# Start and end of a two-layer graph kernel reworked: first layer norm in four parts inside the block loop, split loads, eight-bank score setup, paired final products, buffers shared with the exponent ring

A Trainium2 kernel in raw Bass, reviewed for correctness before it was run.

## The reference

~~~python
import numpy as np
import jax
import jax.numpy as jnp
def _softmax(x, axis=-1):
    return jax.nn.softmax(x, axis=axis)
def _gelu(x):
    return jax.nn.gelu(x, approximate=True)
def _silu(x):
    return jax.nn.silu(x)
def _sigmoid(x):
    return jax.nn.sigmoid(x)
def _layernorm(x, axis=-1, eps=1e-05):
    m = jnp.mean(x, axis=axis, keepdims=True)
    v = jnp.var(x, axis=axis, keepdims=True)
    return (x - m) / jnp.sqrt(v + eps)
def _scatter_add(tgt, idx, src, axis=0):
    return tgt.at[idx].add(src)
def _segment_sum(src, seg, n):
    return jax.ops.segment_sum(src, seg, n)
kernel_name = 'mk_adj_preln_d2_adj_r2_8cb5dd'
def setup_inputs(seed: int=0):
    np.random.seed(seed)
    _w = jnp.asarray
    def _rec_inputs():
        import jax
        import jax.numpy as jnp
        _gk = jax.random.key(seed)
        x = -9.806e-05 + 1 * jax.random.normal(jax.random.fold_in(_gk, 1), (4096, 64), jnp.float32)
        _a = jax.random.bernoulli(jax.random.fold_in(_gk, 2), 0.00390625, (4096, 4096))
        _a = jnp.logical_or(_a, jnp.swapaxes(_a, -1, -2))
        _a = jnp.logical_or(_a, jnp.eye(4096, dtype=bool))
        adj = _a.astype(jnp.int32)
        return (x, adj)
    x, adj = _rec_inputs()
    def _L0_gnn_setup():
        import jax, jax.numpy as jnp
        import numpy as np
        ALPHA = 0.2
        NEG_BIG = -9000000000000000.0
        key = jax.random.key(seed)
        k1, k2, k3, k4, k5 = jax.random.split(key, 5)
        N, M, F_in, F_out = (4096, 4096, 64, 64)
        item_embs = jax.random.normal(k1, (N, F_in), dtype=jnp.float32)
        entity_embs = jax.random.normal(k2, (M, F_in), dtype=jnp.float32)
        adj = jax.random.randint(k3, (N, M), 0, 2, dtype=jnp.int32)
        W = jax.random.normal(k4, (F_in, F_out), dtype=jnp.float32)
        a = jax.random.normal(k5, (2 * F_out, 1), dtype=jnp.float32)
        return {'item_embs': item_embs, 'entity_embs': entity_embs, 'adj': adj, 'W': W, 'a': a}
    _L0_gnn_all = _L0_gnn_setup()
    _L0_gnn_in = {k: v for k, v in _L0_gnn_all.items() if k in ('entity_embs', 'W', 'a')}
    del _L0_gnn_all
    def _L1_gnn_setup():
        import jax, jax.numpy as jnp
        import numpy as np
        N = 8192
        D = 64
        key = jax.random.key(seed)
        k1, k2, k3 = jax.random.split(key, 3)
        x = jax.random.normal(k1, (N, D), dtype=jnp.float32)
        adj_mat = jax.random.randint(k2, (N, N), 0, 2, dtype=jnp.int32)
        U = jax.random.normal(k3, (D, D), dtype=jnp.float32)
        return {'x': x, 'adj_mat': adj_mat, 'U': U}
    _L1_gnn_all = _L1_gnn_setup()
    _L1_gnn_in = {k: v for k, v in _L1_gnn_all.items() if k in ('U',)}
    del _L1_gnn_all
    return {'x': x, 'adj': adj, 'L0_gnn_entity_embs': _L0_gnn_in['entity_embs'], 'L0_gnn_W': _L0_gnn_in['W'], 'L0_gnn_a': _L0_gnn_in['a'], 'L1_gnn_U': _L1_gnn_in['U']}
def reference(x, adj, L0_gnn_entity_embs, L0_gnn_W, L0_gnn_a, L1_gnn_U):
    import jax
    import jax.numpy as jnp
    def _L0_gnn_ref(item_embs, entity_embs, adj, W, a):
        import jax, jax.numpy as jnp
        import numpy as np
        ALPHA = 0.2
        NEG_BIG = -9000000000000000.0
        F_out = W.shape[1]
        Wh = item_embs @ W
        We = entity_embs @ W
        a1 = a[:F_out, 0]
        a2 = a[F_out:, 0]
        scores = (Wh @ a1)[:, None] + (We @ a2)[None, :]
        e = jnp.where(scores > 0, scores, ALPHA * scores)
        e = jnp.where(adj > 0, e, NEG_BIG)
        attention = jax.nn.softmax(e, axis=1)
        entity_emb_weighted = attention @ entity_embs
        h_prime = entity_emb_weighted + item_embs
        return jax.nn.elu(h_prime)
    def _L1_gnn_ref(x, adj_mat, U):
        import jax, jax.numpy as jnp
        import numpy as np
        N = 8192
        D = 64
        a = adj_mat.astype(x.dtype)
        deg = a.sum(axis=0)
        agg = jnp.einsum('ji,jd->id', a, x)
        out = jax.nn.relu(agg @ U.T / deg[:, None])
        return out
    h = jnp.maximum(_layernorm(x, axis=-1), 0.0)
    x = x + _L0_gnn_ref(h, L0_gnn_entity_embs, adj, L0_gnn_W, L0_gnn_a)
    h = jnp.maximum(_layernorm(x, axis=-1), 0.0)
    x = x + _L1_gnn_ref(h, adj, L1_gnn_U)
    return x
_drawn_inputs = setup_inputs
def setup_inputs(seed=0):
    import zlib
    import numpy as np
    out = dict(_drawn_inputs(seed))
    spreads = {}
    factors = {}
    for name, (base, spread) in spreads.items():
        noise = np.random.default_rng([zlib.crc32(name.encode()), seed]).standard_normal(out[name].shape)
        drawn = base * np.exp(spread * noise) if base else spread * noise
        out[name] = jnp.asarray(drawn.astype(out[name].dtype))
    for name, factor in factors.items():
        out[name] = (out[name] * factor).astype(out[name].dtype)
    return out
~~~

## The kernel before

This version passed the check below.

~~~python
from contextlib import ExitStack
import concourse.bass as bass
from concourse import mybir
def graph_layers_kernel(nc: bass.Bass, x, adj, V, W, a, U, out):
    fp32, fp16, bf16 = mybir.dt.float32, mybir.dt.float16, mybir.dt.bfloat16
    ALU = mybir.AluOpType
    ACT = mybir.ActivationFunctionType
    AX = mybir.AxisListType
    P = 128
    N, D = x.shape
    M = V.shape[0]
    NB = N // P
    NC = M // P
    G = 4
    NG = NC // G
    E = D + 1
    CB = 512 // E
    NSUM = -(-NB // CB)
    CLOSE, GATHER = 3, 4
    UNROLL = 6
    LOOPS = (NB - GATHER) // UNROLL
    AHEAD = 2
    BODY = NB - AHEAD - LOOPS * UNROLL
    SLOPE = 0.2
    MASKED = -float(2 ** 53)
    EPS = 1e-5
    H2SCALE = 4096.0
    QUARTER = M // 4
    ADJ_SLOTS, W_SLOTS, PT_SLOTS, T_BANKS = 6, 3, 4, 2
    EXP_AT, ELU_AT = (0, 2, 4, 6), 3
    STORES = 4
    LN1_VAR = 6
    adj_blocks = adj.rearrange("(k p) m -> p k m", p=P)
    x_view = x.rearrange("(k p) d -> p k d", p=P)
    v_view = V.rearrange("(c p) d -> p c d", p=P)
    out_view = out.rearrange("(k p) d -> p k d", p=P)
    ctx = ExitStack()
    with ctx:
        def sb(name, shape, dt=fp32):
            return ctx.enter_context(nc.sbuf_tensor(name, shape, dt))
        def sem(name):
            return ctx.enter_context(nc.semaphore(name))
        adj_ring = [sb(f"adj{i}", [P, M], bf16) for i in range(ADJ_SLOTS)]
        w = [sb(f"w{i}", [P, M]) for i in range(W_SLOTS)]
        mask = sb("mask", [P, M], bf16)
        t_row = sb("t_row", [P, M])
        t_low = sb("t_low", [P, M])
        pt = sb("pt", [P, PT_SLOTS, G * P])
        ident = sb("ident", [P, P])
        x_sb = sb("x_sb", [P, NB, D])
        h1 = sb("h1", [P, NB, D])
        x1 = sb("x1", [P, NB, D])
        ve = sb("ve", [P, NC, E])
        vt = sb("vt", [D, 2, G * P])
        work = w[2][:, 0:NB * D].rearrange("p (k d) -> p k d", d=D)
        w_sb = sb("w_sb", [D, D])
        u_sb = sb("u_sb", [D, D])
        a_sb = sb("a_sb", [D, 2])
        a_rep = sb("a_rep", [D, 2, P])
        wt = sb("wt", [D, D])
        ut = sb("ut", [D, D])
        wa1_row = sb("wa1_row", [P, D])
        wa2_rep = sb("wa2_rep", [D, P])
        s_col = sb("s_col", [P, NB])
        s_high = sb("s_high", [P, NB])
        mean1 = sb("mean1", [P, NB])
        var1 = sb("var1", [P, NB])
        root1 = sb("root1", [P, NB])
        rstd1 = sb("rstd1", [P, NB])
        tmp1 = sb("tmp1", [P, NB])
        w_max = sb("w_max", [P, 1])
        neg_max = sb("neg_max", [P, 2])
        rden = sb("rden", [P, 1])
        hp = sb("hp", [P, D])
        x1_now = sb("x1_now", [P, D])
        hp_low = sb("hp_low", [P, D])
        hp_exp = sb("hp_exp", [P, D])
        hp_pos = sb("hp_pos", [P, D])
        elu = sb("elu", [P, D])
        stats = sb("stats", [P, 6])
        mv = sb("mv", [P, 2])
        var_eps = sb("var_eps", [P, 1])
        rstd2 = sb("rstd2", [P, 2])
        minus_half = sb("minus_half", [P, 1])
        h2s = sb("h2s", [P, D])
        h2c = sb("h2c", [P, D])
        h2hi = sb("h2hi", [P, 2, E], fp16)
        h2lo = sb("h2lo", [P, 2, D], fp16)
        rdeg = sb("rdeg", [P, NB])
        agg = work
        aggt = sb("aggt", [D, 2, G * P])
        fin = h1
        sums = [ctx.enter_context(nc.psum_tensor(f"sums{i}", [P, 512], fp32)) for i in range(NSUM)]
        tb = [ctx.enter_context(nc.psum_tensor(f"tb{i}", [P, 512], fp32)) for i in range(T_BANKS)]
        att = ctx.enter_context(nc.psum_tensor("att", [P, 512], fp32))
        adj_in = [sem(f"adj_in{i}") for i in range(ADJ_SLOTS)]
        small_in, v_in, x_in, out_stored = sem("small_in"), sem("v_in"), sem("x_in"), sem("out_stored")
        consts = sem("consts")
        a_repeated = sem("a_repeated")
        wu_turned = sem("wu_turned")
        wu_copied = sem("wu_copied")
        wa_made = sem("wa_made")
        wa_copied = sem("wa_copied")
        v_turned = sem("v_turned")
        v_copied = sem("v_copied")
        t_made = sem("t_made")
        t_copied = sem("t_copied")
        t_low_done = sem("t_low_done")
        ln1 = sem("ln1")
        root_done = sem("root_done")
        s_done = sem("s_done")
        mask_done = sem("mask_done")
        leaky_done = sem("leaky_done")
        w_done = sem("w_done")
        max_neg = sem("max_neg")
        exp_w = sem("exp_w")
        transposed = sem("transposed")
        weights = sem("weights")
        attended = sem("attended")
        rden_done = sem("rden_done")
        hp_done = sem("hp_done")
        low_done = sem("low_done")
        pos_done = sem("pos_done")
        exp_done = sem("exp_done")
        sum_done = sem("sum_done")
        elu_done = sem("elu_done")
        x1_done = sem("x1_done")
        x1_kept = sem("x1_kept")
        stats_done = sem("stats_done")
        mv_done = sem("mv_done")
        eps_done = sem("eps_done")
        pow_done = sem("pow_done")
        rstd_done = sem("rstd_done")
        norm_done = sem("norm_done")
        relu_done = sem("relu_done")
        hi_done = sem("hi_done")
        lo_done = sem("lo_done")
        gathered = sem("gathered")
        rdeg_done = sem("rdeg_done")
        agg_done = sem("agg_done")
        agg_turned = sem("agg_turned")
        aggt_copied = sem("aggt_copied")
        product_done = sem("product_done")
        fin_done = sem("fin_done")
        block = ctx.enter_context(nc.Block())
        def run_steps(engine, step):
            for k in range(BODY):
                step(k, k, 0)
            with engine.Fori(0, LOOPS) as it:
                for u in range(UNROLL):
                    step(it * UNROLL + (BODY + u), BODY + u, it)
            for k in range(BODY + LOOPS * UNROLL, NB + GATHER):
                step(k, k, 0)
        def wait_all(engine, ready, *pairs):
            for _, value in pairs:
                if not isinstance(value, int):
                    engine.compute_val(value)
            engine.wait_ge(*ready)
            for semaphore, value in pairs:
                engine.wait_ge(semaphore, value)
        def live(s, lag):
            return lag <= s < NB + lag
        def at(tensor, q):
            return tensor[:, bass.ds(q, 1), :].rearrange("p o d -> p (o d)")
        @block.sync
        def _(sp):
            sp.dma_start(w_sb[:, :], W[:, :]).then_inc(small_in, 16)
            sp.dma_start(u_sb[:, :], U[:, :]).then_inc(small_in, 16)
            with nc.allow_non_contiguous_dma(reason="2 x 64 numbers"):
                sp.dma_start(a_sb[:, :], a.rearrange("(h d) o -> d (h o)", h=2)).then_inc(small_in, 16)
            sp.dma_start(ve[:, :, 0:D], v_view).then_inc(v_in, 16)
            sp.dma_start(x_sb[:, :, :], x_view).then_inc(x_in, 16)
            for i in range(STORES):
                sp.wait_ge(fin_done, (i + 1) * (NB // G) // STORES)
                rows = slice(i * NB // STORES, (i + 1) * NB // STORES)
                sp.dma_start(out_view[:, rows, :], fin[:, rows, :]).then_inc(out_stored, 16)
            sp.wait_ge(out_stored, 16 * STORES)
        @block.gpsimd
        def _(pool):
            def load(k, s):
                if s >= ADJ_SLOTS:
                    pool.wait_ge(gathered, k - (ADJ_SLOTS - 1))
                pool.dma_start(adj_ring[s % ADJ_SLOTS][:, :],
                               adj_blocks[:, bass.ds(k, 1), :].rearrange("p o m -> p (o m)"))\
                    .then_inc(adj_in[s % ADJ_SLOTS], 16)
            nc.gpsimd.memset(ident[:, :], 0.0).then_inc(consts, 1)
            pool.wait_ge(consts, 1)
            nc.gpsimd.affine_select(out=ident[:, :], in_=ident[:, :], compare_op=ALU.not_equal, fill=1.0,
                                    base=0, pattern=[[-1, P]], channel_multiplier=1).then_inc(consts, 1)
            for k in range(AHEAD):
                load(k, k)
            nc.gpsimd.memset(ve[:, :, D:E], 1.0).then_inc(consts, 1)
            nc.gpsimd.memset(h2hi[:, :, D:E], H2SCALE).then_inc(consts, 1)
            nc.gpsimd.memset(minus_half[:, :], -0.5).then_inc(consts, 1)
            pool.wait_ge(consts, 5)
            def wait(*pairs):
                wait_all(pool, (consts, 5), *pairs)
            def residual(q, s):
                wait((hp_done, q + 1), *[(exp_done, q)] * (s >= 1))
                nc.gpsimd.tensor_scalar(hp_low[:, :], hp[:, :], 0.0, None, ALU.min).then_inc(low_done, 1)
                wait(*[(x1_done, q)] * (s >= 1))
                nc.gpsimd.tensor_scalar(hp_pos[:, :], hp[:, :], 0.0, None, ALU.max).then_inc(pos_done, 1)
                wait((exp_done, q + 1), (pos_done, q + 1))
                nc.gpsimd.tensor_tensor(elu[:, :], hp_exp[:, :], hp_pos[:, :], ALU.add).then_inc(sum_done, 1)
                wait((sum_done, q + 1))
                nc.gpsimd.tensor_scalar(hp_pos[:, :], elu[:, :], -1.0, None, ALU.add).then_inc(elu_done, 1)
                wait((elu_done, q + 1), *[(x1_kept, q), (norm_done, q)] * (s >= 1))
                nc.gpsimd.tensor_tensor(x1_now[:, :], hp_pos[:, :], at(x_sb, q), ALU.add).then_inc(x1_done, 1)
                wait((x1_done, q + 1))
                nc.gpsimd.tensor_copy(at(x1, q), x1_now[:, :]).then_inc(x1_kept, 1)
            def normalise(q, s):
                wait((mv_done, q + 1))
                nc.gpsimd.tensor_scalar(var_eps[:, :], mv[:, 1:2], EPS, None, ALU.add).then_inc(eps_done, 1)
                wait((eps_done, q + 1))
                nc.gpsimd.tensor_tensor(rstd2[:, 0:1], var_eps[:, :], minus_half[:, :], ALU.pow).then_inc(pow_done, 1)
                wait((pow_done, q + 1))
                nc.gpsimd.tensor_scalar(rstd2[:, 1:2], rstd2[:, 0:1], H2SCALE, None, ALU.mult).then_inc(rstd_done, 1)
                wait((rstd_done, q + 1), *[(relu_done, q)] * (s >= 1))
                nc.gpsimd.tensor_scalar(h2c[:, :], x1_now[:, :], mv[:, 0:1], rstd2[:, 1:2],
                                        ALU.subtract, ALU.mult).then_inc(norm_done, 1)
                wait((norm_done, q + 1), *[(hi_done, q), (lo_done, q)] * (s >= 1))
                nc.gpsimd.tensor_scalar(h2s[:, :], h2c[:, :], 0.0, None, ALU.max).then_inc(relu_done, 1)
                wait((relu_done, q + 1), *[(gathered, q - 1)] * (s >= 2))
                nc.gpsimd.tensor_copy(h2hi[:, s % 2, 0:D], h2s[:, :]).then_inc(hi_done, 1)
                wait((hi_done, q + 1))
                nc.gpsimd.tensor_tensor(h2lo[:, s % 2, :], h2s[:, :], h2hi[:, s % 2, 0:D], ALU.subtract)\
                    .then_inc(lo_done, 1)
            def step(k, s, turn):
                if live(s, CLOSE):
                    residual(k - CLOSE, s - CLOSE)
                    normalise(k - CLOSE, s - CLOSE)
                if s + AHEAD < NB:
                    load(k + AHEAD, s + AHEAD)
            run_steps(pool, step)
        @block.scalar
        def _(act):
            act.wait_ge(small_in, 48)
            for h in range(2):
                nc.scalar.activation(a_rep[:, h, :], a_sb[:, h:h + 1].to_broadcast([D, P]), ACT.Copy)\
                    .then_inc(a_repeated, 1)
            act.wait_ge(wu_turned, 1)
            nc.scalar.activation(wt[:, :], tb[0][0:D, 0:D], ACT.Copy).then_inc(wu_copied, 1)
            nc.scalar.activation(ut[:, :], tb[0][0:D, D:2 * D], ACT.Copy).then_inc(wu_copied, 1)
            act.wait_ge(wa_made, 1)
            nc.scalar.activation(wa1_row[:, :], tb[1][:, 0:D], ACT.Copy).then_inc(wa_copied, 1)
            nc.scalar.activation(wa2_rep[:, :], tb[1][0:D, P:2 * P], ACT.Copy).then_inc(wa_copied, 1)
            for g in range(NG):
                act.wait_ge(v_turned, g + 1)
                if g >= 2:
                    act.wait_ge(t_made, g - 1)
                nc.scalar.activation(vt[:, g % 2, :], tb[g % 2][0:D, :], ACT.Copy).then_inc(v_copied, 1)
                if g >= 1:
                    act.wait_ge(t_made, g)
                    nc.scalar.activation(t_row[:, (g - 1) * 512:g * 512], sums[(g - 1) % 2][:, :], ACT.Copy)\
                        .then_inc(t_copied, 1)
            act.wait_ge(t_made, NG)
            nc.scalar.activation(t_row[:, (NG - 1) * 512:], sums[(NG - 1) % 2][:, :], ACT.Copy).then_inc(t_copied, 1)
            act.wait_ge(ln1, LN1_VAR)
            nc.scalar.activation(root1[:, :], var1[:, :], ACT.Sqrt).then_inc(root_done, 1)
            def exponentials(q, s, part):
                quarter = w[s % W_SLOTS][:, part * QUARTER:(part + 1) * QUARTER]
                act.wait_ge(w_done, q + 1)
                act.wait_ge(max_neg, q + 1)
                nc.scalar.activation(quarter, quarter, ACT.Exp, bias=neg_max[:, s % 2:s % 2 + 1]).then_inc(exp_w, 1)
            def evacuate(q, s, g):
                act.wait_ge(transposed, q * NG + (g + 1))
                if s * NG + g >= PT_SLOTS:
                    act.wait_ge(attended, q * NG + (g + 1 - PT_SLOTS))
                nc.scalar.activation(pt[:, g % PT_SLOTS, :], tb[g % T_BANKS][:, :], ACT.Copy).then_inc(weights, 1)
            def elu_exp(q, s):
                act.wait_ge(low_done, q + 1)
                if s >= 1:
                    act.wait_ge(sum_done, q)
                nc.scalar.activation(hp_exp[:, :], hp_low[:, :], ACT.Exp).then_inc(exp_done, 1)
            def step(k, s, turn):
                for g in range(NG):
                    if live(s, 1) and g in EXP_AT:
                        exponentials(k - 1, s - 1, EXP_AT.index(g))
                    if live(s, CLOSE) and g == ELU_AT:
                        elu_exp(k - CLOSE, s - CLOSE)
                    if live(s, 2):
                        evacuate(k - 2, s - 2, g)
            run_steps(act, step)
            for g in range(NB // G):
                act.wait_ge(agg_turned, g + 1)
                if g >= 2:
                    act.wait_ge(product_done, g - 1)
                nc.scalar.activation(aggt[:, g % 2, :], tb[g % 2][0:D, :], ACT.Copy).then_inc(aggt_copied, 1)
        @block.vector
        def _(dve):
            n = [0]
            def chain(instruction):
                n[0] += 1
                instruction.then_inc(ln1, 1)
                dve.wait_ge(ln1, n[0])
            def wide(col):
                return col[:, :].unsqueeze(2).to_broadcast([P, NB, D])
            dve.wait_ge(x_in, 16)
            chain(nc.vector.tensor_reduce(mean1[:, :], x_sb[:, :, :], AX.X, ALU.add))
            chain(nc.vector.tensor_scalar(mean1[:, :], mean1[:, :], 1.0 / D, None, ALU.mult))
            chain(nc.vector.tensor_tensor(h1[:, :, :], x_sb[:, :, :], wide(mean1), ALU.subtract))
            chain(nc.vector.tensor_tensor(work[:, :, :], h1[:, :, :], h1[:, :, :], ALU.mult))
            chain(nc.vector.tensor_reduce(tmp1[:, :], work[:, :, :], AX.X, ALU.add))
            chain(nc.vector.tensor_scalar(var1[:, :], tmp1[:, :], 1.0 / D, EPS, ALU.mult, ALU.add))
            assert n[0] == LN1_VAR
            dve.wait_ge(root_done, 1)
            chain(nc.vector.reciprocal(rstd1[:, :], root1[:, :]))
            chain(nc.vector.tensor_tensor(tmp1[:, :], rstd1[:, :], rstd1[:, :], ALU.mult))
            chain(nc.vector.tensor_tensor(tmp1[:, :], tmp1[:, :], var1[:, :], ALU.mult))
            chain(nc.vector.tensor_scalar(tmp1[:, :], tmp1[:, :], -0.5, 1.5, ALU.mult, ALU.add))
            chain(nc.vector.tensor_tensor(rstd1[:, :], tmp1[:, :], rstd1[:, :], ALU.mult))
            chain(nc.vector.tensor_tensor(h1[:, :, :], h1[:, :, :], wide(rstd1), ALU.mult))
            chain(nc.vector.tensor_scalar(h1[:, :, :], h1[:, :, :], 0.0, None, ALU.max))
            dve.wait_ge(wa_copied, 2)
            chain(nc.vector.tensor_tensor(work[:, :, :], h1[:, :, :],
                                          wa1_row[:, :].unsqueeze(1).to_broadcast([P, NB, D]), ALU.mult))
            chain(nc.vector.tensor_reduce(s_col[:, :], work[:, :, :], AX.X, ALU.add))
            nc.vector.tensor_scalar(s_high[:, :], s_col[:, :], 1.0 - SLOPE, None, ALU.mult).then_inc(s_done, 1)
            for g in range(NG):
                dve.wait_ge(t_copied, g + 1)
                part = slice(g * 512, (g + 1) * 512)
                nc.vector.tensor_scalar(t_low[:, part], t_row[:, part], SLOPE, None, ALU.mult).then_inc(t_low_done, 1)
            def make_mask(k, s, turn):
                dve.wait_ge(adj_in[s % ADJ_SLOTS], turn * 16 + 16 * (s // ADJ_SLOTS + 1))
                if s >= 1:
                    dve.wait_ge(w_done, k)
                nc.vector.tensor_scalar(mask[:, :], adj_ring[s % ADJ_SLOTS][:, :], 0.0, MASKED, ALU.is_le, ALU.mult)\
                    .then_inc(mask_done, 1)
            def leaky(k, s):
                dve.wait_ge(t_low_done, NG)
                if s >= W_SLOTS:
                    dve.wait_ge(transposed, (k - (W_SLOTS - 1)) * NG)
                nc.vector.scalar_tensor_tensor(out=w[s % W_SLOTS][:, :], in0=t_row[:, :],
                                               scalar=s_high[:, bass.ds(k, 1)], in1=t_low[:, :],
                                               op0=ALU.add, op1=ALU.max).then_inc(leaky_done, 1)
            def add_mask(k, s):
                wait_all(dve, (t_copied, NG), (mask_done, k + 1), (leaky_done, k + 1), *[(max_neg, k)] * (s >= 1))
                nc.vector.tensor_tensor_reduce(
                    out=w[s % W_SLOTS][:, :], in0=mask[:, :], in1=w[s % W_SLOTS][:, :], scale=1.0,
                    scalar=-3.0e38, op0=ALU.add, op1=ALU.max, accum_out=w_max[:, :]).then_inc(w_done, 1)
            def negate(k, s):
                dve.wait_ge(w_done, k + 1)
                if s >= 2:
                    dve.wait_ge(exp_w, 4 * (k - 1))
                nc.vector.tensor_scalar(neg_max[:, s % 2:s % 2 + 1], w_max[:, :], -1.0, None, ALU.mult)\
                    .then_inc(max_neg, 1)
            def divide(q, s):
                dve.wait_ge(attended, q * NG + NG)
                nc.vector.reciprocal(rden[:, :], att[:, D:E]).then_inc(rden_done, 1)
                dve.wait_ge(rden_done, q + 1)
                if s >= 1:
                    dve.wait_ge(pos_done, q)
                nc.vector.scalar_tensor_tensor(out=hp[:, :], in0=att[:, 0:D], scalar=rden[:, 0:1], in1=at(h1, q),
                                               op0=ALU.mult, op1=ALU.add).then_inc(hp_done, 1)
            def statistics(q, s):
                dve.wait_ge(x1_done, q + 1)
                nc.vector.bn_stats(stats[:, :], x1_now[:, :]).then_inc(stats_done, 1)
                dve.wait_ge(x_in, 16)
                dve.wait_ge(stats_done, q + 1)
                if s >= 1:
                    dve.wait_ge(norm_done, q)
                nc.vector.bn_aggr(mv[:, :], stats[:, :]).then_inc(mv_done, 1)
            def step(k, s, turn):
                if live(s, CLOSE):
                    divide(k - CLOSE, s - CLOSE)
                if live(s, 0):
                    make_mask(k, s, turn)
                    leaky(k, s)
                if live(s, CLOSE):
                    statistics(k - CLOSE, s - CLOSE)
                if live(s, 0):
                    add_mask(k, s)
                    negate(k, s)
            run_steps(dve, step)
            dve.wait_ge(gathered, NB)
            for b in range(NSUM):
                c0, m = b * CB, min(CB, NB - b * CB)
                bank = sums[b][:, 0:m * E].rearrange("p (c e) -> p c e", e=E)
                nc.vector.reciprocal(rdeg[:, c0:c0 + m], bank[:, :, D:E].rearrange("p c o -> p (c o)"))\
                    .then_inc(rdeg_done, 1)
                dve.wait_ge(rdeg_done, b + 1)
                nc.vector.tensor_tensor(agg[:, c0:c0 + m, :], bank[:, :, 0:D],
                                        rdeg[:, c0:c0 + m].unsqueeze(2).to_broadcast([P, m, D]), ALU.mult)\
                    .then_inc(agg_done, 1)
            dve.wait_ge(x1_kept, NB)
            for g in range(NB // G):
                dve.wait_ge(product_done, g + 1)
                nc.vector.scalar_tensor_tensor(out=fin[:, g * G:(g + 1) * G, :],
                                               in0=sums[g % 2][:, 0:G * D].rearrange("p (c d) -> p c d", d=D),
                                               scalar=0.0, in1=x1[:, g * G:(g + 1) * G, :],
                                               op0=ALU.max, op1=ALU.add).then_inc(fin_done, 1)
        @block.tensor
        def _(pe):
            def turn_over(out_ap, in_ap, rows=P):
                return nc.tensor.transpose(out_ap, in_ap, ident[0:rows, 0:rows])
            pe.wait_ge(consts, 2)
            pe.wait_ge(small_in, 48)
            turn_over(tb[0][0:D, 0:D], w_sb[:, :], D)
            turn_over(tb[0][0:D, D:2 * D], u_sb[:, :], D).then_inc(wu_turned, 1)
            pe.wait_ge(a_repeated, 2)
            pe.wait_ge(wu_copied, 2)
            nc.tensor.matmul(tb[1][:, 0:D], a_rep[:, 0, :], wt[:, :], start=True, stop=True)
            nc.tensor.matmul(tb[1][0:D, P:2 * P], wt[:, :], a_rep[:, 1, :], start=True, stop=True).then_inc(wa_made, 1)
            pe.wait_ge(v_in, 16)
            pe.wait_ge(wa_copied, 2)
            def make_t(g):
                pe.wait_ge(v_copied, g + 1)
                if g >= 2:
                    pe.wait_ge(t_copied, g - 1)
                nc.tensor.matmul(sums[g % 2][:, :], wa2_rep[:, :], vt[:, g % 2, :], start=True, stop=True)\
                    .then_inc(t_made, 1)
            for g in range(NG):
                if g >= 2:
                    pe.wait_ge(v_copied, g - 1)
                for i in range(G):
                    last = turn_over(tb[g % 2][0:D, i * P:(i + 1) * P], ve[:, g * G + i, 0:D])
                last.then_inc(v_turned, 1)
                if g >= 1:
                    make_t(g - 1)
            make_t(NG - 1)
            pe.wait_ge(consts, 5)
            pe.wait_ge(t_copied, NG)
            def transposes(q, s, g):
                pe.wait_ge(exp_w, 4 * q + (g // 2 + 1))
                if s == 0 and g < T_BANKS:
                    pe.wait_ge(v_copied, NG)
                else:
                    pe.wait_ge(weights, q * NG + (g + 1 - T_BANKS))
                for i in range(G):
                    c = g * G + i
                    last = turn_over(tb[g % T_BANKS][:, i * P:(i + 1) * P], w[s % W_SLOTS][:, c * P:(c + 1) * P])
                last.then_inc(transposed, 1)
            def attend(q, s, g):
                pe.wait_ge(weights, q * NG + (g + 1))
                if g == 0 and s >= 1:
                    pe.wait_ge(hp_done, q)
                for i in range(G):
                    c = g * G + i
                    last = nc.tensor.matmul(att[:, 0:E], pt[:, g % PT_SLOTS, i * P:(i + 1) * P], ve[:, c, :],
                                            start=(c == 0), stop=(c == NC - 1))
                last.then_inc(attended, 1)
            def gather(q, s, chunks):
                if chunks[0] == 0:
                    pe.wait_ge(lo_done, q + 1)
                    pe.wait_ge(hi_done, q + 1)
                for c in chunks:
                    columns = adj_ring[s % ADJ_SLOTS][:, c * P:(c + 1) * P]
                    bank, at0 = sums[c // CB], (c % CB) * E
                    nc.tensor.matmul(bank[:, at0:at0 + E], columns, h2hi[:, s % 2, :],
                                     start=(s == 0 and c % CB == 0), stop=False, skip_group_check=True)
                    last = nc.tensor.matmul(bank[:, at0:at0 + D], columns, h2lo[:, s % 2, :],
                                            start=False, stop=(s == NB - 1), skip_group_check=True)
                if chunks[-1] == NC - 1:
                    last.then_inc(gathered, 1)
            def step(k, s, turn):
                for g in range(NG):
                    if live(s, 2):
                        transposes(k - 2, s - 2, g)
                        if g >= 1:
                            attend(k - 2, s - 2, g - 1)
                    if live(s, GATHER):
                        gather(k - GATHER, s - GATHER, range(g * G, g * G + G))
                if live(s, 2):
                    attend(k - 2, s - 2, NG - 1)
            run_steps(pe, step)
            def product(g):
                pe.wait_ge(aggt_copied, g + 1)
                if g >= 2:
                    pe.wait_ge(fin_done, g - 1)
                for i in range(G):
                    last = nc.tensor.matmul(sums[g % 2][:, i * D:(i + 1) * D], aggt[:, g % 2, i * P:(i + 1) * P],
                                            ut[:, :], start=True, stop=True)
                last.then_inc(product_done, 1)
            for g in range(NB // G):
                pe.wait_ge(agg_done, min(NSUM, ((g + 1) * G - 1) // CB + 1) if g else 2)
                if g >= 2:
                    pe.wait_ge(aggt_copied, g - 1)
                for i in range(G):
                    last = turn_over(tb[g % 2][0:D, i * P:(i + 1) * P], agg[:, g * G + i, :])
                last.then_inc(agg_turned, 1)
                if g >= 1:
                    product(g - 1)
            product(NB // G - 1)
_INS = ['x', 'adj', 'L0_gnn_entity_embs', 'L0_gnn_W', 'L0_gnn_a', 'L1_gnn_U']
_OUTS = [((4096, 64), 'float32')]
def kernel(**inputs):
    import numpy as _np
    import concourse.bacc as _bacc
    from concourse import mybir as _mybir
    from concourse.bass_utils import run_bass_kernel_spmd as _run
    nc = _bacc.Bacc("TRN2", target_bir_lowering=False, num_devices=1)
    arrays, args = {}, []
    for name in _INS:
        a = _np.ascontiguousarray(inputs[name])
        arrays[f"in_{name}_dram"] = a
        args.append(nc.dram_tensor(f"in_{name}_dram", a.shape, _mybir.dt.from_np(a.dtype), kind="ExternalInput").ap())
    for i, (shape, dtype) in enumerate(_OUTS):
        dt = _mybir.dt.from_np(_np.dtype(dtype))
        args.append(nc.dram_tensor(f"out_{i}_dram", shape, dt, kind="ExternalOutput").ap())
    graph_layers_kernel(nc, *args)
    r = _run(nc, [arrays], core_ids=[0])
    return r.results[0]["out_0_dram"]
~~~

## The change

The change shortens the serial head and tail of the kernel. The first layer norm runs in four parts of eight blocks: part 0 before the loop, parts 1 to 3 at the end of steps 3, 4 and 5. Its inverse root moves to GpSimd as a power, which removes the Sqrt activation and the Newton step. Loads of `x` and `V` are split so that work starts on the first quarter, and the `t` row is built across all eight PSUM banks at once. At the end, a block-diagonal `ut` handles two blocks per matmul, and `vt` and `aggt` live in ring buffers that should be idle at that time.

~~~diff
--- before.py
+++ after.py
@@ -27,10 +27,12 @@
     H2SCALE = 4096.0
     QUARTER = M // 4
     ADJ_SLOTS, W_SLOTS, PT_SLOTS, T_BANKS = 6, 3, 4, 2
     EXP_AT, ELU_AT = (0, 2, 4, 6), 3
-    STORES = 4
-    LN1_VAR = 6
+    PARTS = 4
+    PB = NB // PARTS
+    LN1_AT = (None, 3, 4, 5)
+    LN1_OPS, LN1_VAR = 10, 6
     adj_blocks = adj.rearrange("(k p) m -> p k m", p=P)
     x_view = x.rearrange("(k p) d -> p k d", p=P)
     v_view = V.rearrange("(c p) d -> p c d", p=P)
     out_view = out.rearrange("(k p) d -> p k d", p=P)
@@ -50,23 +52,21 @@
         x_sb = sb("x_sb", [P, NB, D])
         h1 = sb("h1", [P, NB, D])
         x1 = sb("x1", [P, NB, D])
         ve = sb("ve", [P, NC, E])
-        vt = sb("vt", [D, 2, G * P])
+        vt = w[1][0:D, :].rearrange("p (g c) -> p g c", g=NG)
         work = w[2][:, 0:NB * D].rearrange("p (k d) -> p k d", d=D)
         w_sb = sb("w_sb", [D, D])
-        u_sb = sb("u_sb", [D, D])
+        u_sb = sb("u_sb", [P, P])
         a_sb = sb("a_sb", [D, 2])
         a_rep = sb("a_rep", [D, 2, P])
         wt = sb("wt", [D, D])
-        ut = sb("ut", [D, D])
+        ut = sb("ut", [P, P])
         wa1_row = sb("wa1_row", [P, D])
         wa2_rep = sb("wa2_rep", [D, P])
-        s_col = sb("s_col", [P, NB])
         s_high = sb("s_high", [P, NB])
         mean1 = sb("mean1", [P, NB])
         var1 = sb("var1", [P, NB])
-        root1 = sb("root1", [P, NB])
         rstd1 = sb("rstd1", [P, NB])
         tmp1 = sb("tmp1", [P, NB])
         w_max = sb("w_max", [P, 1])
         neg_max = sb("neg_max", [P, 2])
@@ -80,36 +80,40 @@
         stats = sb("stats", [P, 6])
         mv = sb("mv", [P, 2])
         var_eps = sb("var_eps", [P, 1])
         rstd2 = sb("rstd2", [P, 2])
-        minus_half = sb("minus_half", [P, 1])
+        minus_half = sb("minus_half", [P, PB])
         h2s = sb("h2s", [P, D])
         h2c = sb("h2c", [P, D])
         h2hi = sb("h2hi", [P, 2, E], fp16)
         h2lo = sb("h2lo", [P, 2, D], fp16)
         rdeg = sb("rdeg", [P, NB])
         agg = work
-        aggt = sb("aggt", [D, 2, G * P])
+        aggt = w[0][:, 0:NB // 2 * P].rearrange("p (g c) -> p g c", g=PARTS)
         fin = h1
         sums = [ctx.enter_context(nc.psum_tensor(f"sums{i}", [P, 512], fp32)) for i in range(NSUM)]
         tb = [ctx.enter_context(nc.psum_tensor(f"tb{i}", [P, 512], fp32)) for i in range(T_BANKS)]
         att = ctx.enter_context(nc.psum_tensor("att", [P, 512], fp32))
+        end_banks = [tb[0], tb[1], att, tb[0]]
+        v_banks = [*sums, att, *tb]
         adj_in = [sem(f"adj_in{i}") for i in range(ADJ_SLOTS)]
-        small_in, v_in, x_in, out_stored = sem("small_in"), sem("v_in"), sem("x_in"), sem("out_stored")
+        wa_in, u_in, out_stored = sem("wa_in"), sem("u_in"), sem("out_stored")
+        v_in = [sem(f"v_in{i}") for i in range(PARTS)]
+        x_in = [sem(f"x_in{i}") for i in range(PARTS)]
+        u_zero = sem("u_zero")
         consts = sem("consts")
         a_repeated = sem("a_repeated")
-        wu_turned = sem("wu_turned")
-        wu_copied = sem("wu_copied")
+        w_turned = sem("w_turned")
+        w_copied = sem("w_copied")
         wa_made = sem("wa_made")
         wa_copied = sem("wa_copied")
         v_turned = sem("v_turned")
         v_copied = sem("v_copied")
         t_made = sem("t_made")
         t_copied = sem("t_copied")
         t_low_done = sem("t_low_done")
         ln1 = sem("ln1")
-        root_done = sem("root_done")
-        s_done = sem("s_done")
+        rstd1_done = sem("rstd1_done")
         mask_done = sem("mask_done")
         leaky_done = sem("leaky_done")
         w_done = sem("w_done")
         max_neg = sem("max_neg")
@@ -163,19 +167,23 @@
         def at(tensor, q):
             return tensor[:, bass.ds(q, 1), :].rearrange("p o d -> p (o d)")
         @block.sync
         def _(sp):
-            sp.dma_start(w_sb[:, :], W[:, :]).then_inc(small_in, 16)
-            sp.dma_start(u_sb[:, :], U[:, :]).then_inc(small_in, 16)
+            sp.dma_start(w_sb[:, :], W[:, :]).then_inc(wa_in, 16)
             with nc.allow_non_contiguous_dma(reason="2 x 64 numbers"):
-                sp.dma_start(a_sb[:, :], a.rearrange("(h d) o -> d (h o)", h=2)).then_inc(small_in, 16)
-            sp.dma_start(ve[:, :, 0:D], v_view).then_inc(v_in, 16)
-            sp.dma_start(x_sb[:, :, :], x_view).then_inc(x_in, 16)
-            for i in range(STORES):
-                sp.wait_ge(fin_done, (i + 1) * (NB // G) // STORES)
-                rows = slice(i * NB // STORES, (i + 1) * NB // STORES)
+                sp.dma_start(a_sb[:, :], a.rearrange("(h d) o -> d (h o)", h=2)).then_inc(wa_in, 16)
+            for i in range(PARTS):
+                chunks = slice(i * NC // PARTS, (i + 1) * NC // PARTS)
+                sp.dma_start(ve[:, chunks, 0:D], v_view[:, chunks, :]).then_inc(v_in[i], 16)
+                if i == 0:
+                    sp.wait_ge(u_zero, 1)
+                    for h in range(2):
+                        sp.dma_start(u_sb[h * D:(h + 1) * D, h * D:(h + 1) * D], U[:, :]).then_inc(u_in, 16)
+            for i in range(PARTS):
+                rows = slice(i * PB, (i + 1) * PB)
+                sp.wait_ge(fin_done, i + 1)
                 sp.dma_start(out_view[:, rows, :], fin[:, rows, :]).then_inc(out_stored, 16)
-            sp.wait_ge(out_stored, 16 * STORES)
+            sp.wait_ge(out_stored, 16 * PARTS)
         @block.gpsimd
         def _(pool):
             def load(k, s):
                 if s >= ADJ_SLOTS:
@@ -194,8 +202,14 @@
             nc.gpsimd.memset(minus_half[:, :], -0.5).then_inc(consts, 1)
             pool.wait_ge(consts, 5)
             def wait(*pairs):
                 wait_all(pool, (consts, 5), *pairs)
+            def rstd1_part(i):
+                part = slice(i * PB, (i + 1) * PB)
+                pool.wait_ge(consts, 5)
+                pool.wait_ge(ln1, i * LN1_OPS + LN1_VAR)
+                nc.gpsimd.tensor_tensor(rstd1[:, part], var1[:, part], minus_half[:, :], ALU.pow).then_inc(rstd1_done, 1)
+            rstd1_part(0)
             def residual(q, s):
                 wait((hp_done, q + 1), *[(exp_done, q)] * (s >= 1))
                 nc.gpsimd.tensor_scalar(hp_low[:, :], hp[:, :], 0.0, None, ALU.min).then_inc(low_done, 1)
                 wait(*[(x1_done, q)] * (s >= 1))
@@ -211,9 +225,9 @@
             def normalise(q, s):
                 wait((mv_done, q + 1))
                 nc.gpsimd.tensor_scalar(var_eps[:, :], mv[:, 1:2], EPS, None, ALU.add).then_inc(eps_done, 1)
                 wait((eps_done, q + 1))
-                nc.gpsimd.tensor_tensor(rstd2[:, 0:1], var_eps[:, :], minus_half[:, :], ALU.pow).then_inc(pow_done, 1)
+                nc.gpsimd.tensor_tensor(rstd2[:, 0:1], var_eps[:, :], minus_half[:, 0:1], ALU.pow).then_inc(pow_done, 1)
                 wait((pow_done, q + 1))
                 nc.gpsimd.tensor_scalar(rstd2[:, 1:2], rstd2[:, 0:1], H2SCALE, None, ALU.mult).then_inc(rstd_done, 1)
                 wait((rstd_done, q + 1), *[(relu_done, q)] * (s >= 1))
                 nc.gpsimd.tensor_scalar(h2c[:, :], x1_now[:, :], mv[:, 0:1], rstd2[:, 1:2],
@@ -228,36 +242,34 @@
             def step(k, s, turn):
                 if live(s, CLOSE):
                     residual(k - CLOSE, s - CLOSE)
                     normalise(k - CLOSE, s - CLOSE)
+                if s in LN1_AT:
+                    rstd1_part(LN1_AT.index(s))
                 if s + AHEAD < NB:
                     load(k + AHEAD, s + AHEAD)
             run_steps(pool, step)
         @block.scalar
         def _(act):
-            act.wait_ge(small_in, 48)
+            for i in range(PARTS):
+                rows = slice(i * PB, (i + 1) * PB)
+                act.dma_start(x_sb[:, rows, :], x_view[:, rows, :]).then_inc(x_in[i], 16)
+            act.wait_ge(wa_in, 32)
             for h in range(2):
                 nc.scalar.activation(a_rep[:, h, :], a_sb[:, h:h + 1].to_broadcast([D, P]), ACT.Copy)\
                     .then_inc(a_repeated, 1)
-            act.wait_ge(wu_turned, 1)
-            nc.scalar.activation(wt[:, :], tb[0][0:D, 0:D], ACT.Copy).then_inc(wu_copied, 1)
-            nc.scalar.activation(ut[:, :], tb[0][0:D, D:2 * D], ACT.Copy).then_inc(wu_copied, 1)
+            act.wait_ge(w_turned, 1)
+            nc.scalar.activation(wt[:, :], tb[0][0:D, 0:D], ACT.Copy).then_inc(w_copied, 1)
             act.wait_ge(wa_made, 1)
             nc.scalar.activation(wa1_row[:, :], tb[1][:, 0:D], ACT.Copy).then_inc(wa_copied, 1)
             nc.scalar.activation(wa2_rep[:, :], tb[1][0:D, P:2 * P], ACT.Copy).then_inc(wa_copied, 1)
+            nc.scalar.activation(ut[:, :], tb[1][:, 2 * P:3 * P], ACT.Copy).then_inc(wa_copied, 1)
             for g in range(NG):
                 act.wait_ge(v_turned, g + 1)
-                if g >= 2:
-                    act.wait_ge(t_made, g - 1)
-                nc.scalar.activation(vt[:, g % 2, :], tb[g % 2][0:D, :], ACT.Copy).then_inc(v_copied, 1)
-                if g >= 1:
-                    act.wait_ge(t_made, g)
-                    nc.scalar.activation(t_row[:, (g - 1) * 512:g * 512], sums[(g - 1) % 2][:, :], ACT.Copy)\
-                        .then_inc(t_copied, 1)
-            act.wait_ge(t_made, NG)
-            nc.scalar.activation(t_row[:, (NG - 1) * 512:], sums[(NG - 1) % 2][:, :], ACT.Copy).then_inc(t_copied, 1)
-            act.wait_ge(ln1, LN1_VAR)
-            nc.scalar.activation(root1[:, :], var1[:, :], ACT.Sqrt).then_inc(root_done, 1)
+                nc.scalar.activation(vt[:, g, :], v_banks[g][0:D, :], ACT.Copy).then_inc(v_copied, 1)
+            for g in range(NG):
+                act.wait_ge(t_made, g + 1)
+                nc.scalar.activation(t_row[:, g * 512:(g + 1) * 512], v_banks[g][:, :], ACT.Copy).then_inc(t_copied, 1)
             def exponentials(q, s, part):
                 quarter = w[s % W_SLOTS][:, part * QUARTER:(part + 1) * QUARTER]
                 act.wait_ge(w_done, q + 1)
                 act.wait_ge(max_neg, q + 1)
@@ -280,43 +292,40 @@
                         elu_exp(k - CLOSE, s - CLOSE)
                     if live(s, 2):
                         evacuate(k - 2, s - 2, g)
             run_steps(act, step)
-            for g in range(NB // G):
+            for g in range(PARTS):
                 act.wait_ge(agg_turned, g + 1)
-                if g >= 2:
-                    act.wait_ge(product_done, g - 1)
-                nc.scalar.activation(aggt[:, g % 2, :], tb[g % 2][0:D, :], ACT.Copy).then_inc(aggt_copied, 1)
+                nc.scalar.activation(aggt[:, g, :], end_banks[g][:, :], ACT.Copy).then_inc(aggt_copied, 1)
         @block.vector
         def _(dve):
             n = [0]
             def chain(instruction):
                 n[0] += 1
                 instruction.then_inc(ln1, 1)
                 dve.wait_ge(ln1, n[0])
-            def wide(col):
-                return col[:, :].unsqueeze(2).to_broadcast([P, NB, D])
-            dve.wait_ge(x_in, 16)
-            chain(nc.vector.tensor_reduce(mean1[:, :], x_sb[:, :, :], AX.X, ALU.add))
-            chain(nc.vector.tensor_scalar(mean1[:, :], mean1[:, :], 1.0 / D, None, ALU.mult))
-            chain(nc.vector.tensor_tensor(h1[:, :, :], x_sb[:, :, :], wide(mean1), ALU.subtract))
-            chain(nc.vector.tensor_tensor(work[:, :, :], h1[:, :, :], h1[:, :, :], ALU.mult))
-            chain(nc.vector.tensor_reduce(tmp1[:, :], work[:, :, :], AX.X, ALU.add))
-            chain(nc.vector.tensor_scalar(var1[:, :], tmp1[:, :], 1.0 / D, EPS, ALU.mult, ALU.add))
-            assert n[0] == LN1_VAR
-            dve.wait_ge(root_done, 1)
-            chain(nc.vector.reciprocal(rstd1[:, :], root1[:, :]))
-            chain(nc.vector.tensor_tensor(tmp1[:, :], rstd1[:, :], rstd1[:, :], ALU.mult))
-            chain(nc.vector.tensor_tensor(tmp1[:, :], tmp1[:, :], var1[:, :], ALU.mult))
-            chain(nc.vector.tensor_scalar(tmp1[:, :], tmp1[:, :], -0.5, 1.5, ALU.mult, ALU.add))
-            chain(nc.vector.tensor_tensor(rstd1[:, :], tmp1[:, :], rstd1[:, :], ALU.mult))
-            chain(nc.vector.tensor_tensor(h1[:, :, :], h1[:, :, :], wide(rstd1), ALU.mult))
-            chain(nc.vector.tensor_scalar(h1[:, :, :], h1[:, :, :], 0.0, None, ALU.max))
-            dve.wait_ge(wa_copied, 2)
-            chain(nc.vector.tensor_tensor(work[:, :, :], h1[:, :, :],
-                                          wa1_row[:, :].unsqueeze(1).to_broadcast([P, NB, D]), ALU.mult))
-            chain(nc.vector.tensor_reduce(s_col[:, :], work[:, :, :], AX.X, ALU.add))
-            nc.vector.tensor_scalar(s_high[:, :], s_col[:, :], 1.0 - SLOPE, None, ALU.mult).then_inc(s_done, 1)
+            def normalise_part(i):
+                part = slice(i * PB, (i + 1) * PB)
+                xp, hh, ww = x_sb[:, part, :], h1[:, part, :], work[:, part, :]
+                mean, var, tmp, rstd = mean1[:, part], var1[:, part], tmp1[:, part], rstd1[:, part]
+                def wide(col):
+                    return col.unsqueeze(2).to_broadcast([P, PB, D])
+                dve.wait_ge(x_in[i], 16)
+                chain(nc.vector.tensor_reduce(mean, xp, AX.X, ALU.add))
+                chain(nc.vector.tensor_scalar(mean, mean, 1.0 / D, None, ALU.mult))
+                chain(nc.vector.tensor_tensor(hh, xp, wide(mean), ALU.subtract))
+                chain(nc.vector.tensor_tensor(ww, hh, hh, ALU.mult))
+                chain(nc.vector.tensor_reduce(tmp, ww, AX.X, ALU.add))
+                chain(nc.vector.tensor_scalar(var, tmp, 1.0 / D, EPS, ALU.mult, ALU.add))
+                assert n[0] == i * LN1_OPS + LN1_VAR
+                dve.wait_ge(rstd1_done, i + 1)
+                chain(nc.vector.scalar_tensor_tensor(out=hh, in0=hh, scalar=0.0, in1=wide(rstd), op0=ALU.max, op1=ALU.mult))
+                dve.wait_ge(wa_copied, 3)
+                chain(nc.vector.tensor_tensor(ww, hh, wa1_row[:, :].unsqueeze(1).to_broadcast([P, PB, D]), ALU.mult))
+                chain(nc.vector.tensor_reduce(tmp, ww, AX.X, ALU.add))
+                chain(nc.vector.tensor_scalar(s_high[:, part], tmp, 1.0 - SLOPE, None, ALU.mult))
+            nc.vector.memset(u_sb[:, :], 0.0).then_inc(u_zero, 1)
+            normalise_part(0)
             for g in range(NG):
                 dve.wait_ge(t_copied, g + 1)
                 part = slice(g * 512, (g + 1) * 512)
                 nc.vector.tensor_scalar(t_low[:, part], t_row[:, part], SLOPE, None, ALU.mult).then_inc(t_low_done, 1)
@@ -354,9 +363,9 @@
                                                op0=ALU.mult, op1=ALU.add).then_inc(hp_done, 1)
             def statistics(q, s):
                 dve.wait_ge(x1_done, q + 1)
                 nc.vector.bn_stats(stats[:, :], x1_now[:, :]).then_inc(stats_done, 1)
-                dve.wait_ge(x_in, 16)
+                dve.wait_ge(x_in[0], 16)
                 dve.wait_ge(stats_done, q + 1)
                 if s >= 1:
                     dve.wait_ge(norm_done, q)
                 nc.vector.bn_aggr(mv[:, :], stats[:, :]).then_inc(mv_done, 1)
@@ -370,8 +379,10 @@
                     statistics(k - CLOSE, s - CLOSE)
                 if live(s, 0):
                     add_mask(k, s)
                     negate(k, s)
+                if s in LN1_AT:
+                    normalise_part(LN1_AT.index(s))
             run_steps(dve, step)
             dve.wait_ge(gathered, NB)
             for b in range(NSUM):
                 c0, m = b * CB, min(CB, NB - b * CB)
@@ -382,50 +393,47 @@
                 nc.vector.tensor_tensor(agg[:, c0:c0 + m, :], bank[:, :, 0:D],
                                         rdeg[:, c0:c0 + m].unsqueeze(2).to_broadcast([P, m, D]), ALU.mult)\
                     .then_inc(agg_done, 1)
             dve.wait_ge(x1_kept, NB)
-            for g in range(NB // G):
+            for g in range(PARTS):
+                rows = slice(g * PB, (g + 1) * PB)
                 dve.wait_ge(product_done, g + 1)
-                nc.vector.scalar_tensor_tensor(out=fin[:, g * G:(g + 1) * G, :],
-                                               in0=sums[g % 2][:, 0:G * D].rearrange("p (c d) -> p c d", d=D),
-                                               scalar=0.0, in1=x1[:, g * G:(g + 1) * G, :],
-                                               op0=ALU.max, op1=ALU.add).then_inc(fin_done, 1)
+                nc.vector.scalar_tensor_tensor(out=fin[:, rows, :], in0=sums[g][:, :].rearrange("p (c d) -> p c d", d=D),
+                                               scalar=0.0, in1=x1[:, rows, :], op0=ALU.max, op1=ALU.add)\
+                    .then_inc(fin_done, 1)
         @block.tensor
         def _(pe):
             def turn_over(out_ap, in_ap, rows=P):
                 return nc.tensor.transpose(out_ap, in_ap, ident[0:rows, 0:rows])
             pe.wait_ge(consts, 2)
-            pe.wait_ge(small_in, 48)
-            turn_over(tb[0][0:D, 0:D], w_sb[:, :], D)
-            turn_over(tb[0][0:D, D:2 * D], u_sb[:, :], D).then_inc(wu_turned, 1)
-            pe.wait_ge(a_repeated, 2)
-            pe.wait_ge(wu_copied, 2)
-            nc.tensor.matmul(tb[1][:, 0:D], a_rep[:, 0, :], wt[:, :], start=True, stop=True)
-            nc.tensor.matmul(tb[1][0:D, P:2 * P], wt[:, :], a_rep[:, 1, :], start=True, stop=True).then_inc(wa_made, 1)
-            pe.wait_ge(v_in, 16)
-            pe.wait_ge(wa_copied, 2)
-            def make_t(g):
+            pe.wait_ge(wa_in, 32)
+            turn_over(tb[0][0:D, 0:D], w_sb[:, :], D).then_inc(w_turned, 1)
+            for g in range(NG):
+                if g % (NG // PARTS) == 0:
+                    pe.wait_ge(v_in[g // (NG // PARTS)], 16)
+                if v_banks[g] is tb[0]:
+                    pe.wait_ge(w_copied, 1)
+                if v_banks[g] is tb[1]:
+                    pe.wait_ge(wa_copied, 3)
+                for i in range(G):
+                    last = turn_over(v_banks[g][0:D, i * P:(i + 1) * P], ve[:, g * G + i, 0:D])
+                last.then_inc(v_turned, 1)
+                if g == 0:
+                    pe.wait_ge(a_repeated, 2)
+                    pe.wait_ge(w_copied, 1)
+                    pe.wait_ge(u_in, 32)
+                    nc.tensor.matmul(tb[1][:, 0:D], a_rep[:, 0, :], wt[:, :], start=True, stop=True)
+                    nc.tensor.matmul(tb[1][0:D, P:2 * P], wt[:, :], a_rep[:, 1, :], start=True, stop=True)
+                    turn_over(tb[1][:, 2 * P:3 * P], u_sb[:, :]).then_inc(wa_made, 1)
+            pe.wait_ge(wa_copied, 3)
+            for g in range(NG):
                 pe.wait_ge(v_copied, g + 1)
-                if g >= 2:
-                    pe.wait_ge(t_copied, g - 1)
-                nc.tensor.matmul(sums[g % 2][:, :], wa2_rep[:, :], vt[:, g % 2, :], start=True, stop=True)\
-                    .then_inc(t_made, 1)
-            for g in range(NG):
-                if g >= 2:
-                    pe.wait_ge(v_copied, g - 1)
-                for i in range(G):
-                    last = turn_over(tb[g % 2][0:D, i * P:(i + 1) * P], ve[:, g * G + i, 0:D])
-                last.then_inc(v_turned, 1)
-                if g >= 1:
-                    make_t(g - 1)
-            make_t(NG - 1)
+                nc.tensor.matmul(v_banks[g][:, :], wa2_rep[:, :], vt[:, g, :], start=True, stop=True).then_inc(t_made, 1)
             pe.wait_ge(consts, 5)
             pe.wait_ge(t_copied, NG)
             def transposes(q, s, g):
                 pe.wait_ge(exp_w, 4 * q + (g // 2 + 1))
-                if s == 0 and g < T_BANKS:
-                    pe.wait_ge(v_copied, NG)
-                else:
+                if s > 0 or g >= T_BANKS:
                     pe.wait_ge(weights, q * NG + (g + 1 - T_BANKS))
                 for i in range(G):
                     c = g * G + i
                     last = turn_over(tb[g % T_BANKS][:, i * P:(i + 1) * P], w[s % W_SLOTS][:, c * P:(c + 1) * P])
@@ -464,24 +472,22 @@
                     attend(k - 2, s - 2, NG - 1)
             run_steps(pe, step)
             def product(g):
                 pe.wait_ge(aggt_copied, g + 1)
-                if g >= 2:
-                    pe.wait_ge(fin_done, g - 1)
                 for i in range(G):
-                    last = nc.tensor.matmul(sums[g % 2][:, i * D:(i + 1) * D], aggt[:, g % 2, i * P:(i + 1) * P],
-                                            ut[:, :], start=True, stop=True)
+                    pair = slice(i * P, (i + 1) * P)
+                    last = nc.tensor.matmul(sums[g][:, pair], aggt[:, g, pair], ut[:, :], start=True, stop=True)
                 last.then_inc(product_done, 1)
-            for g in range(NB // G):
-                pe.wait_ge(agg_done, min(NSUM, ((g + 1) * G - 1) // CB + 1) if g else 2)
-                if g >= 2:
-                    pe.wait_ge(aggt_copied, g - 1)
+            for g in range(PARTS):
+                pe.wait_ge(agg_done, ((g + 1) * PB - 1) // CB + 1)
+                if g == PARTS - 1:
+                    product(0)
                 for i in range(G):
-                    last = turn_over(tb[g % 2][0:D, i * P:(i + 1) * P], agg[:, g * G + i, :])
+                    b = g * PB + 2 * i
+                    last = turn_over(end_banks[g][:, i * P:(i + 1) * P], agg[:, b:b + 2, :].rearrange("p b d -> p (b d)"))
                 last.then_inc(agg_turned, 1)
-                if g >= 1:
-                    product(g - 1)
-            product(NB // G - 1)
+            for g in range(1, PARTS):
+                product(g)
 _INS = ['x', 'adj', 'L0_gnn_entity_embs', 'L0_gnn_W', 'L0_gnn_a', 'L1_gnn_U']
 _OUTS = [((4096, 64), 'float32')]
 def kernel(**inputs):
     import numpy as _np
~~~

## The check

The check is the build for the chip, then a run in the instruction-level simulator with its race detector on. The run must end, and the outputs must be finite and agree with the reference within bounds. The ways it can end:

A. it passes
B. a data race: two accesses to the same memory (SBUF, PSUM or DRAM) that nothing orders, a PSUM bank conflict among them
C. a semaphore race: a wait that different increments can meet, or an increment or clear that is not ordered with a wait and can change what the wait sees
D. deadlock or hang: instructions wait on each other for ever, whether the build finds the cycle, the simulator stops, or the run times out
E. NaN or inf turns up in an output or on the way
F. wrong values: finite, but they differ from the reference by more than the check allows
G. a read of memory that was never written or still holds another tile's data, or an access out of bounds
H. the build refuses the kernel: no space, an operand or instruction that the hardware rules do not allow, or a check of the builder such as low-precision accumulation
I. the chip stops the program with an error

## The review, before the run

Sizes: NB = NC = 32, NG = 8, PB = 8, NSUM = 5, BODY = 6. The step `s` takes 0..5, then 6..11 in the loop, then 30..35. `s in LN1_AT` is therefore true exactly once each for 3, 4 and 5.

**Checked and found safe**
- `ln1`: six operations before the power and four after give `LN1_OPS` = 10. GpSimd waits for 6, 16, 26 and 36. DVE then holds on `rstd1_done`, so the count cannot run on.
- The power on GpSimd reads `minus_half` after `consts` 5, and `var1` and `rstd1` are split by part. `max(x-mean, 0)*rstd` equals the old form because `rstd` > 0.
- Deadlock: in step 3 GpSimd waits for `ln1` 16 only after `normalise(0)`, whose `mv_done` DVE gives before `normalise_part(1)`. No cycle was found in steps 3 to 5 either; `load(6)` waits for `gathered` 1, which PE reaches.
- Setup banks: `v_banks` is sums0-4, att, tb0, tb1. PE waits for `w_copied` before refilling tb0 and for `wa_copied` 3 before refilling tb1. Each score matmul waits for `v_copied` g+1. `pe.wait_ge(t_copied, NG)` frees all eight banks, so dropping the `v_copied` wait in `transposes` is fine.
- `vt` in `w[1]`: `leaky(1)` comes after `t_copied` 8, which follows `t_made` 8, so PE has finished reading.
- `u_sb`: `u_zero` orders the memset before both DMAs, and PE waits for `u_in` 32. The off-diagonal zeros are written.
- Tail: `agg_done` waits are 2, 3, 4, 5. `product(0)` waits for `aggt_copied` 1 before tb0 is reused. `aggt` in `w[0]` and `agg` in `w[2]` begin after the last transposes. Pair columns map to blocks `g*8+2i+h` correctly.
- Gather flags are unchanged. The first start matmul per bank clears the old bits, consistent with the Trainium skill, "PSUM — Partial Sum Buffer".

**Least trusted: `work` inside the loop**
`work = w[2][:, 0:NB * D]` still aliases the third exponent slot. That was harmless when the whole norm ran before the loop. `normalise_part` now writes `ww = work[:, part, :]` at the end of steps 3, 4 and 5, while the ring is live.

- Part 1, step 3: `ww` is `w[2][:, 512:1024]`. `leaky(2)` filled `w[2]` with block 2 in step 2, and PE reads it in `transposes(2, 2, 1)` in its step 4.
  - DVE's waits in step 3 reach `attended` 8, `transposed` 8 and `x1_done` 1. The last goes back to `elu_exp(0)`, which sits after `exponentials(2)` parts 0 and 1 but proves nothing about the transposes of block 2.
  - PE waits there for `exp_w` 9 and `weights` 16, plus `lo_done` 1 from the gather. None of these follows `normalise_part(1)`. The DVE write and PE read are unordered.
- Part 2, step 4: columns 1024..1535. `x1_done` 2 follows `elu_exp(1)`, which follows `evacuate(2, 2, 2)` and so `transposed` 19. This part happens to be ordered.
- Part 3, step 5: columns 1536..2047. `leaky(5)` and `add_mask(5)` have just put block 5 into `w[2]`, and `negate(5)` has released ACT through `max_neg` 6. `exponentials(5)` part 1 reads and writes columns 1024..2047 in place while DVE writes `hh*hh` and `hh*wa1_row` there. No semaphore separates them.

The `chain` waits order DVE only against itself. The next wait that protects slot 2 is `transposed` in `leaky(5)` and later `leaky(8)`, too late in both cases.

If the detector missed it, attention weights of blocks 2 or 5 would hold layer-norm scratch, giving finite but wrong rows. The detector should stop the run first. A scratch buffer outside the ring would remove the conflict.

Chances: A 4, B 84, C 2, D 2, E 1, F 4, G 1, H 2, I 0.

Forecast: B

## The result

The version failed with a data race.

~~~text
RaceCondition: Single-core race (core 0)
WRITE(w2) without proper synchronization with prior op READ(w2) which is PE instruction #185, but this WRITE is only synchronized with PE instructions through #124.
Prior Instruction I-2495 :  PE Matmult wait:S[weights]>=16 out=[dt.float32@tb1_set:[[512, 128], [1, 128]]] in=[dt.float32@ident_set:[[128, 128], [1, 128]], dt.float32@w2_set+512:[[4096, 128], [1, 128]]] start_tensor_calc=True stop_tensor_calc=True is_transpose=True tile_size=(128, 128) tile_position=(0, 0) 
Current Instruction I-1743 : DVE TensorTensor wait:S[ln1]>=13 out=[dt.float32@w2_set+512:[[4096, 128], [1, 512]]] in=[dt.float32@h1_set+512:[[2048, 128], [1, 512]], dt.float32@h1_set+512:[[2048, 128], [1, 512]]] op=AluOpType.mult  update:S[ln1]++1
~~~

## The repair

A later version passed the same check. Against the failing version:

~~~diff
--- before.py
+++ after.py
@@ -54,7 +54,7 @@
         x1 = sb("x1", [P, NB, D])
         ve = sb("ve", [P, NC, E])
         vt = w[1][0:D, :].rearrange("p (g c) -> p g c", g=NG)
-        work = w[2][:, 0:NB * D].rearrange("p (k d) -> p k d", d=D)
+        work = x1
         w_sb = sb("w_sb", [D, D])
         u_sb = sb("u_sb", [P, P])
         a_sb = sb("a_sb", [D, 2])
@@ -87,7 +87,7 @@
         h2hi = sb("h2hi", [P, 2, E], fp16)
         h2lo = sb("h2lo", [P, 2, D], fp16)
         rdeg = sb("rdeg", [P, NB])
-        agg = work
+        agg = w[2][:, 0:NB * D].rearrange("p (k d) -> p k d", d=D)
         aggt = w[0][:, 0:NB // 2 * P].rearrange("p (g c) -> p g c", g=PARTS)
         fin = h1
         sums = [ctx.enter_context(nc.psum_tensor(f"sums{i}", [P, 512], fp32)) for i in range(NSUM)]
~~~

## Which parts matter

Each of these was run through the same check:

- only the part of the repair at lines 57 to 57 (from `work = w[2][:, 0:NB * D].rearrange("p (k d) -> p k d", d=D)`) of the failing version: gave wrong values ("output 0 (4096, 64): relative error 5.376e-01 (under 2e-2 is asked for); farthest at (2941, 20): 0.5738115906715393 for 9.388547897338867")
- only the part of the repair at lines 90 to 90 (from `agg = work`) of the failing version: failed with a data race, as before

## Why

**The fault.** Two lines do it together. `work = w[2][:, 0:NB * D].rearrange("p (k d) -> p k d", d=D)` puts the layer-norm scratch inside slot 2 of the exponent ring. `if s in LN1_AT:` then calls `normalise_part` for parts 1 to 3 at the end of DVE steps 3, 4 and 5. Before the change the whole norm ended before the loop, so the alias was harmless.

**The write.** Part 0 uses `ln1` 1 to 10. In part 1, operations 11 to 13 are the reduce, the scale and the subtract. The instruction carrying `wait:S[ln1]>=13` is therefore `tensor_tensor(ww, hh, hh, ALU.mult)` of part 1, at the end of step 3. It writes columns 512 to 1023 of `w[2]`.

**The read.** `S[weights]>=16` is `q * NG + (g + 1 - T_BANKS)` with q = 2 and g = 1. That is the first transpose of group 1 of block 2, in PE step 4, reading from column 512.

**The two numbers.** Counting one PE instruction per matmul or transpose, setup has 1 + 32 + 3 + 8 = 44. Step 2 adds 64, giving 108. In step 3, #109 to #112 are the transposes of group 0 and #113 to #116 those of group 1. An attend takes #117 to #120, and the transposes of group 2 take #121 to #124. Step 3 ends at #172. Step 4 has four transposes to #176 and eight gather matmuls to #184, so #185 is the read above.

DVE knows PE through #124 by one path. `statistics(0)` waits for `x1_done` 1, which needs `exp_done` 1. `elu_exp(0)` runs on ACT after `evacuate(1, 1, 2)`, which waited for `transposed` 11. Nothing carries DVE from #124 to #185, and no wait that PE makes up to #185 follows part 1.

**More damage from the same alias.** In step 5, `add_mask(5)` has filled `w[2]` and `negate(5)` has released ACT. Part 3 then writes columns 1536 to 2047 over block 5, unordered with `exponentials(5)`. The tool stopped at part 1, so this is read from the code and not run.

**The repair.** `work = x1` is the cure. It removes the shared bytes, so it does not merely silence the check. `x1` is free when the scratch is used:
- Part i writes rows 8i to 8i+7.
- Parts 1 to 3 run in DVE steps 3 to 5, when GpSimd can have copied only rows 0 to 2: row 3 needs `hp_done` 4, which DVE gives in step 6.
- Part 0 ends before the loop, and the copies of rows 0 to 7 follow it through `hp_done`.

The `agg` line does nothing against the race. Alone it names the same bytes as `agg = work` did, and that run raced as before. It is needed only because `agg` followed `work`. With line 57 alone, the tail writes `agg` over `x1` before `fin` adds `x1`. In that run the check reported no race but wrong values, 0.57 in place of 9.39 at the farthest point. The two lines are needed together.

The split loads, `v_banks`, the GpSimd power, the paired `ut` product, `vt` in `w[1]` and `aggt` in `w[0]` stand unchanged in the passing version and had no part in the failure.

**Not settled.** No run shows what values the racing version would give, or whether the detector would also have reported part 3.

## On a chip

It would do harm on a chip: "Trainium Architecture — The Big Picture" says that engines run in parallel and synchronise only through semaphores, so block 2's columns 512 to 1023 would depend on timing. By the code, block 5 is worse: its group 3 transposes come after `attend(5, 5, 0)`, which waits for `hp_done` 5 and so for part 3, so PE reads scratch or its exponential unless an element's exponential reads before both DVE writes and lands after both. This rests on that page and the code; no chip run is shown.

## The review in hindsight

The review was right in both letter and place. The deciding step was to ask what else lives in `w[2]` now that `normalise_part` runs inside the loop, and then to treat each part on its own. For part 1 it named the exact pair that the tool reported: the `ww` write in step 3 and `transposes(2, 2, 1)` in PE step 4, with `weights` 16. It also checked the reverse direction, stating that none of PE's waits at that point follows part 1.

It closed part 2 properly with `transposed` 19, so it did not call every overlap a race.

One step stopped short. It said of `elu_exp(0)` that it "proves nothing about the transposes of block 2", which is true, but it did not carry `x1_done` 1 on to `transposed` 11. That would have given the limit #124 in the message.

Its proposed remedy, "A scratch buffer outside the ring", did not mention that `agg = work` follows the alias. A fresh buffer would serve both uses (not run), but moving `work` alone to `x1` gave wrong values.

## What to carry to other kernels

When work moves from before a loop into it, list every buffer it touches, aliases included, and ask who owns those bytes at the new time. Check each trip separately, because one part may be ordered by a chain through other engines while its neighbour is not. When an alias is moved to cure a race, follow every other name defined from it: here `agg = work` turned half the repair into wrong values.
